# A change to a kernel

A Trainium2 kernel in raw Bass. Each change is traced through the code before it is run; then its result is given, and at the end why.

## The inputs

From the reference program:

~~~python
kernel_name = 'mk_lm_tower_d1_tok_ids1024_r4_afb59c'
~~~

The reference program's inputs, by name, type and shape:

~~~text
x: int32 [8, 512]
L0_tok_embeddings: float32 [8000, 256]
L0_attn_Wk: float32 [256, 256]
L0_attn_bk: float32 [256]
L0_attn_Wq: float32 [256, 256]
L0_attn_bq: float32 [256]
L0_attn_Wv: float32 [256, 256]
L0_attn_bv: float32 [256]
L0_attn_Wbeta: float32 [16, 256]
L0_attn_bbeta: float32 [16]
L0_attn_conv_k: float32 [256, 4]
L0_attn_conv_q: float32 [256, 4]
L0_attn_conv_v: float32 [256, 4]
L0_attn_rms_w: float32 [16]
L0_attn_Wout: float32 [256, 256]
L0_attn_bout: float32 [256]
L0_ffn_router_DE: float32 [256, 8]
L0_ffn_w_in_shared_FD: float32 [512, 256]
L0_ffn_w_out_shared_DF: float32 [256, 512]
L0_ffn_w_swiglu_FD: float32 [512, 256]
L0_ffn_w_in_eDF: float32 [8, 256, 512]
L0_ffn_w_swiglu_eDF: float32 [8, 256, 512]
L0_ffn_w_out_eFD: float32 [8, 512, 256]
~~~

## The kernel

This version passes the check below. Parts that the changes do not touch are left out, as marked.

~~~python
from contextlib import ExitStack
import numpy as np
import concourse.bass as bass
from concourse import mybir
P = 128
B, L, D = 8, 512, 256
H, DH = 16, 16
C = 32
TILES = L // P
NT = B * TILES
CH = P // C
KH = D // P
VOCAB = 8000
E, F = 8, 512
FK = F // P
# ... lines 16 to 21 stand in the diff
U32 = mybir.dt.uint32
ALU = mybir.AluOpType
ACT = mybir.ActivationFunctionType
AX = mybir.AxisListType.X
class Chain:
    def __init__(self, eng, sem, base=0):
        self.eng, self.sem, self.base, self.n = eng, sem, base, 0
    def did(self, ins):
        ins.then_inc(self.sem, 1)
        self.n += 1
        return self.n
    def wait(self, n=None):
        self.eng.wait_ge(self.sem, self.base + (self.n if n is None else n) + 1)
def wait_apart(dve, tick, sem, value):
    dve.wait_ge(sem, value + 1)
    dve.memset(tick, 0.0)
def consts():
    tri = lambda n: n * (n + 1) / 2.0
    p = np.arange(P)
    where, parts, at = {}, [], 0
    def add(name, a):
        nonlocal at
        a = np.asarray(a, np.float64).reshape(P, -1)
        where[name] = (at, a.shape[1])
        parts.append(a)
        at += a.shape[1]
# ... lines 48 to 65 left out
            for t in range(TILES):
                back[:, t, u, m, :] = p[:, None] == (32 * t + H * u + (m * P + p[None, :]) // DH)
    add("to_heads", fwd)
# ... lines 69 to 74 stand in the diff
          where):
    n_dram = nc.dram_tensor("chunk_gram_dram", [B, HP, L, ROW], F32, kind="Internal").ap()
    x_dram = nc.dram_tensor("chunk_inverse_dram", [B, HP, L, ROW], F32, kind="Internal").ap()
    kT_dram = nc.dram_tensor("k_channels_dram", [B, P, KH * L], F32, kind="Internal").ap()
# ... lines 79 to 84 stand in the diff
        def sb(ctx, name, shape, dt=F32):
            return ctx.enter_context(nc.sbuf_tensor(name, shape, dt))
        def ps(ctx, name, shape):
            return ctx.enter_context(nc.psum_tensor(name, shape, F32))
        def sem(ctx, name):
            made.append(ctx.enter_context(nc.semaphore(name)))
            return made[-1]
        def start_at_one():
            with nc.Block() as block:
                @block.sync
                def _(sp):
                    for s in made:
# ... lines 97 to 103 stand in the diff
            return cst[:, a:a + n]
        ident = table("ident")
        headblock = table("headblock")
        with ExitStack() as ctx:
            ids_sb = sb(ctx, "ids_sb", [P, NT], I32)
# ... lines 109 to 118 left out
            xT = sb(ctx, "xT", [P, KH, L])
# ... lines 120 to 130 left out
            neta = sb(ctx, "neta", [P, TILES, H])
            k_tok = sb(ctx, "k_tok", [P, TILES, D])
            v_tok = sb(ctx, "v_tok", [P, TILES, D])
# ... lines 134 to 139 stand in the diff
            p_p = [ps(ctx, f"p_p{i}", [P, L]) for i in range(2)]
            p_g = [ps(ctx, f"p_g{i}", [P, TILES, 2, ROW]) for i in range(4)]
            p_n = [p_g[i][:].rearrange("p t g x -> p (t g x)") for i in range(2)]
# ... lines 143 to 148 stand in the diff
            s_xT = sem(ctx, "xT_ready")
            s_bps = sem(ctx, "beta_summed")
            s_lin = sem(ctx, "beta_biased")
# ... lines 152 to 158 left out
            s_std = sem(ctx, "std_ready")
# ... lines 160 to 178 left out
            CHAIN_A = 6 * (TAPS - 1) + 1 + 2 + 1 + 2 * (C - 1) - 1
            start_at_one()
            with nc.Block() as block:
                @block.sync
                def _(sp):
                    sp.dma_start(ids_sb[:], ids).then_inc(s_ids, 16)
# ... lines 185 to 190 stand in the diff
                        sp.dma_start(qT_dram[b], qT[:].rearrange("p k l -> p (k l)")).then_inc(s_st, 16)
                        sp.wait_ge(s_kt, b * 2 + 3)
                        sp.dma_start(k_dram[b], k_tok[:].rearrange("p t d -> p (t d)")).then_inc(s_st, 16)
                        sp.wait_ge(s_bv, b * 4 + 5)
                        sp.dma_start(bv_dram[b], bv[:].rearrange("p t h u d -> p (t h u d)")).then_inc(s_st, 16)
                        sp.wait_ge(s_inv, b + 1)
                        sp.wait_ge(s_ng, b * 8 + 9)
                        for t in range(TILES):
                            sp.dma_start(n_dram[b, :, t * P:(t + 1) * P, :].rearrange("g p x -> p g x"),
                                         ng[:, t]).then_inc(s_ngst, 16)
                        sp.wait_ge(s_ngst, b * 64 + 65)
                        sp.dma_start(nx[:].rearrange("p i g j -> p (i g j)"),
                                     n_dram[b].rearrange("g (c i) x -> (g c) (i x)", i=C)).then_inc(s_nx, 16)
# ... lines 204 to 213 stand in the diff
                    for t in range(NT):
                        pool.indirect_dma_start(h[:, t, :], None, emb, bass.IndirectOffsetOnAxis(ids_sb[:, t:t + 1].bitcast(U32), 0),
                                                bounds_check=VOCAB - 1, oob_is_err=False).then_inc(s_emb, 16)
                    pool.wait_ge(s_emb, 16 * NT)
                @block.tensor
                def _(pe):
                    pe.wait_ge(s_w, 16 * 6 + 1)
                    with pe.Fori(0, B) as b:
# ... lines 222 to 259 left out
                        for u in range(4):
# ... lines 261 to 266 left out
                            for s in range(4):
                                t, k = 2 * (u % 2) + s // 2, s % 2
                                src = kT[:, k, t * P:(t + 1) * P] if u < 2 else cv[:, 2, k, t * P:(t + 1) * P]
# ... lines 270 to 280 left out
                def _(act):
# ... lines 282 to 284 left out
                    with act.Fori(0, B) as b:
# ... lines 286 to 303 left out
                        for k in range(KH):
                            for e in range(2):
                                a, _n = where["parity"]
                                act.activation(kM[:, k, e, :], kT[:, k, :], ACT.Copy,
                                               scale=cst[:, a + e:a + e + 1]).then_inc(s_km, 1)
# ... lines 309 to 318 left out
                def _(dve):
# ... lines 320 to 333 left out
                    with dve.Fori(0, B) as b:
                        link = Chain(dve, s_chain, b * CHAIN_A)
# ... lines 336 to 343 left out
                        for n in range(6):
# ... lines 345 to 348 left out
                            for j in range(TAPS):
# ... lines 350 to 353 left out
                                else:
                                    link.wait()
                                    ins = dve.scalar_tensor_tensor(cv[:, p, m, :], x, w, cv[:, p, m, :], ALU.mult, ALU.add)
# ... lines 357 to 369 left out
                        for n in range(4):
                            dst = (kT, qT)[n // KH]
# ... lines 372 to 375 left out
                        for u in range(4):
                            t = slice(2 * (u % 2), 2 * (u % 2) + 2)
                            dve.wait_ge(s_kt if u < 2 else s_vt, b * 2 + u % 2 + 2)
                            src = (k_tok if u < 2 else v_tok)[:, t, :].rearrange("p t (h d) -> p t h d", d=DH)
# ... lines 380 to 405 left out
        with ExitStack() as ctx:
# ... lines 407 to 436 left out
            xn = sb(ctx, "xn", [P, D])
            xnT = sb(ctx, "xnT", [P, KH, P])
            score = sb(ctx, "score", [P, E])
# ... lines 440 to 446 stand in the diff
            p_r = ps(ctx, "p_r", [P, L])
            p_acc = ps(ctx, "p_acc", [P, 2, KH, P])
            p_st = [ps(ctx, f"p_st{i}", [P, KH, 2, P]) for i in range(2)]
            p_o = ps(ctx, "p_o", [P, 2, KH, P])
            p_out = ps(ctx, "p_out", [P, L])
            names = ("b_weights", "batch_loaded", "xbd_zeroed", "xbd_loaded0", "xbd_loaded1", "q_masked", "yz_summed", "yz_out",
                     "y_transposed", "yT_ready", "weights_summed", "weights_masked", "state_cleared", "old_reads",
# ... lines 454 to 463 stand in the diff
                def _(sp):
                    for dst, src in ((wout_sb[:], wout), (router_sb[:], router), (bout_sb[:], bout), (rms_sb[:], rms)):
                        sp.dma_start(dst, src).then_inc(S["b_weights"], 16)
                    sp.wait_ge(S["xbd_zeroed"], 2 + 1)
                    with sp.Fori(0, B) as b:
                        sp.wait_ge(S["o_summed"], b * TILES + 1)
                        sp.wait_ge(S["d_summed"], b * TILES + 1)
                        sp.wait_ge(S["q_masked"], b * 4 + 1)
                        for dst, src in ((kT[:].rearrange("p k l -> p (k l)"), kT_dram[b]),
                                         (qT[:].rearrange("p k l -> p (k l)"), qT_dram[b]),
                                         (k_tok[:].rearrange("p t d -> p (t d)"), k_dram[b]),
                                         (bv[:].rearrange("p t h d -> p (t h d)"), bv_dram[b])):
                            sp.dma_start(dst, src).then_inc(S["batch_loaded"], 16)
                        for t in range(TILES):
                            sp.wait_ge(S["yz_summed"], b * TILES + max(t - 1, 0) + 1)
                            for c in range(CH):
                                for g in range(HP):
                                    sp.dma_start(xbd[t % 2][c * C:(c + 1) * C, g, :, c * C:(c + 1) * C],
                                                 x_dram[b, g, t * P + c * C:t * P + (c + 1) * C, :].rearrange(
                                                     "p (e i) -> p e i", e=2)).then_inc(S[f"xbd_loaded{t % 2}"], 16)
                @block.gpsimd
                def _(pool):
                    for i in range(2):
                        pool.memset(xbd[i][:], 0.0).then_inc(S["xbd_zeroed"], 1)
                    pool.wait_ge(S["b_weights"], 64 + 1)
                    with pool.Fori(0, B) as b:
                        def residual(t):
                            pool.wait_ge(S["xn_ready"], b * TILES + t + 1)
                            pool.tensor_tensor(hb[:], h[:, b * TILES + t, :], bout_sb[:], ALU.add).then_inc(S["hb_ready"], 1)
                        for t in range(TILES):
                            if t:
                                residual(t - 1)
                            pool.wait_ge(S["u_ready"], b * NC_BATCH + (t + 1) * CH + 1)
                            pool.wait_ge(S["d_summed"], b * TILES + t + 1)
                            a, _n = where["tri_before"]
                            pool.tensor_tensor(uw[:], u[:], cst[:, a + t:a + t + 1].to_broadcast([P, D]),
                                               ALU.mult).then_inc(S["uw_ready"], 1)
                        residual(TILES - 1)
                @block.tensor
                def _(pe):
                    pe.wait_ge(S["b_weights"], 64 + 1)
                    with pe.Fori(0, B) as b:
                        def tile0(t):
                            return b * TILES + t
# ... lines 508 to 564 left out
                        def new_reads(t):
                            pe.wait_ge(S["od_ready"], tile0(t) + 2)
                            pe.wait_ge(S["weights_masked"], tile0(t) * 4 + 5)
                            for hd in range(H):
                                ins = pe.matmul(p_o[:, 0, hd // 8, (hd % 8) * DH:(hd % 8 + 1) * DH], st[t % 2][:, hd, :],
                                                u[:, hd * DH:(hd + 1) * DH], start=False, stop=(hd == H - 1),
                                                skip_group_check=True)
# ... lines 572 to 581 left out
                            pe.wait_ge(S["score_copied"], tile0(t) + 1)
# ... lines 583 to 590 left out
                        def route(t):
                            pe.wait_ge(S["xnT_ready"], tile0(t) + 2)
                            for k in range(KH):
                                ins = pe.matmul(p_out[:, D:D + E], xnT[:, k, :], router_sb[:, k, :], start=(k == 0), stop=(k == KH - 1))
                            ins.then_inc(S["scored"], 1)
# ... lines 596 to 637 left out
                def _(act):
                    act.wait_ge(S["b_weights"], 64 + 1)
                    with act.Fori(0, B) as b:
                        def tile0(t):
                            return b * TILES + t
# ... lines 643 to 653 left out
                        def od_out(t):
# ... lines 655 to 657 left out
                            act.activation(od[:], p_o[:, 1, :, :].rearrange("p k l -> p (k l)"), ACT.Copy,
                                           scale=cst[:, a + t:a + t + 1]).then_inc(S["od_ready"], 1)
# ... lines 660 to 663 left out
                            act.wait_ge(S["oms_ready"], tile0(t) + 2)
                            act.activation(orms[:], oms[:], ACT.Sqrt).then_inc(S["orms_ready"], 1)
                        def row_sqrt(t):
                            act.wait_ge(S["var_ready"], tile0(t) + 2)
                            act.activation(std[:], rstd[:], ACT.Sqrt).then_inc(S["std_ready"], 1)
                        def oT_out(t):
                            act.wait_ge(S["o_transposed"], tile0(t) + 2)
                            act.activation(oT[:].rearrange("p k l -> p (k l)"), p_tr[:, 0:D], ACT.Copy,
                                           scale=rms_sb[:, 0:1]).then_inc(S["oT_ready"], 1)
# ... lines 673 to 680 left out
                        for k in range(KH):
                            for e in range(2):
                                a, _n = where["parity"]
                                act.activation(qM[:, k, e, :], qT[:, k, :], ACT.Copy,
                                               scale=cst[:, a + e:a + e + 1]).then_inc(S["q_masked"], 1)
# ... lines 686 to 698 left out
                        head_sqrt(TILES - 1)
                        oT_out(TILES - 1)
# ... lines 701 to 708 stand in the diff
                    with dve.Fori(0, B) as b:
                        link = Chain(dve, S["vector_chain_b"], b * CHAIN_B)
                        def tile0(t):
                            return b * TILES + t
                        def update(t, c):
# ... lines 714 to 720 left out
                            dve.tensor_tensor(u[r, :], z_tok[t % 2][r, :], p_r[r, 0:D], ALU.subtract).then_inc(S["u_ready"], 1)
                            dve.wait_ge(S["w_summed"], n + 2)
                            dve.tensor_tensor(w_bd[:], p_acc[:, 0], headblock.unsqueeze(1).to_broadcast([P, KH, P]),
                                              ALU.mult).then_inc(S["w_ready"], 1)
# ... lines 725 to 743 left out
                            dve.tensor_scalar(oms[:], oms[:], 1.0 / DH, 1e-6, ALU.mult, ALU.add).then_inc(S["oms_ready"], 1)
                            dve.wait_ge(S["orms_ready"], tile0(t) + 2)
# ... lines 746 to 749 left out
                        def residual_norm(t):
# ... lines 751 to 755 left out
                            wait_apart(dve, tick[:], link.sem, link.base + link.n)
                            link.did(dve.bn_stats(stats[:], hh))
                            wait_apart(dve, tick[:], link.sem, link.base + link.n)
                            link.did(dve.bn_aggr(mv[:], stats[:]))
                            link.wait()
                            dve.tensor_scalar(rstd[:], mv[:, 1:2], 1e-5, None, ALU.add).then_inc(S["var_ready"], 1)
                            dve.wait_ge(S["std_ready"], tile0(t) + 2)
                            link.did(dve.reciprocal(rstd[:], std[:]))
                            link.wait()
                            dve.tensor_scalar(xn[:], hh, mv[:, 0:1], rstd[:, 0:1], ALU.subtract, ALU.mult).then_inc(S["xn_ready"], 1)
# ... lines 766 to 773 stand in the diff
                            wait_apart(dve, tick[:], link.sem, link.base + link.n)
                            link.did(dve.max_index(best_at[:], best[:], score[:]))
# ... lines 776 to 785 stand in the diff
                        dve.memset(d_bd[:], 0.0).then_inc(S["state_cleared"], 1)
                        for n in range(4):
                            mask(0, n)
                        for t in range(TILES):
# ... lines 790 to 805 left out
                            dve.tensor_tensor(d_bd[:], p_acc[:, 1], headblock.unsqueeze(1).to_broadcast([P, KH, P]),
                                              ALU.mult).then_inc(S["d_ready"], 1)
# ... lines 808 to 810 left out
                            if last:
                                copy_score(t - 1)
                                gate(t - 1)
                        head_norm(TILES - 1)
                        residual_norm(TILES - 1)
# ... lines 816 to 928 stand in the diff
def kernel(**inputs):
    import concourse.bacc as _bacc
    from concourse.bass_utils import run_bass_kernel_spmd as _run
    x = {k: np.asarray(v) for k, v in inputs.items()}
# ... lines 933 to 935 left out
    arrays = {
# ... lines 937 to 946 left out
        "rms": np.tile(x[a + "rms_w"], P // DH).reshape(P, 1),
# ... lines 948 to 960 left out
~~~

## The check

Each version is built for the chip and then run in the instruction-level simulator with its race detector on. The run must end, and the outputs must be finite and agree with the reference within bounds. A version can fail by a data race, a semaphore race, a deadlock, NaN or inf, wrong values, a read of memory that it has not written, or a refusal by the build. The simulator fills memory that was never written with NaN and refuses most reads of bytes that still belong to an earlier tile.

## Change 1, to the kernel above

~~~diff
--- before.py
+++ after.py
@@ -16,6 +16,8 @@
 TAPS = 4
 HP = H // 2
 NC_BATCH = L // C
+TOP = 2
+SLOTS = TOP * B * L // P + E - 1
 ROW = 2 * C
 F32 = mybir.dt.float32
 I32 = mybir.dt.int32
@@ -69,6 +71,10 @@
     add("to_channels", back)
     k = np.arange(C)
     add("unit", np.broadcast_to((k[:, None, None] == k[None, None, :]) * np.ones((1, 2, 1)), (P, C, 2, C)))
+    add("before", p[:, None] < p[None, :])
+    add("ones", np.ones((P, P)))
+    add("slot", np.broadcast_to(np.arange(SLOTS) * P, (P, SLOTS)))
+    add("zeros_nt", np.zeros((P, NT)))
     add("experts", np.broadcast_to(np.arange(E), (P, E)))
     return np.concatenate(parts, 1).astype(np.float32), where
 def build(nc, ids, emb, wqkv, wbeta, wout, router, conv_w, qkv_b, bbeta, bout, rms, const, w_in, w_sw, w_out, out,
@@ -79,6 +85,8 @@
     qT_dram = nc.dram_tensor("q_channels_dram", [B, P, KH * L], F32, kind="Internal").ap()
     k_dram = nc.dram_tensor("k_tokens_dram", [B, P, TILES * D], F32, kind="Internal").ap()
     bv_dram = nc.dram_tensor("beta_kv_dram", [B, P, TILES * 2 * D], F32, kind="Internal").ap()
+    xs_dram = nc.dram_tensor("slots_in_dram", [(SLOTS + 1) * P, D], F32, kind="Internal").ap()
+    ys_dram = nc.dram_tensor("slots_out_dram", [SLOTS * P, D], F32, kind="Internal").ap()
     xn_dram = nc.dram_tensor("ffn_input_dram", [NT, P, D], F32, kind="Internal").ap()
     made = []
     with ExitStack() as top:
@@ -97,7 +105,8 @@
                         sp.sem_inc(s, 1)
             made.clear()
         h = sb(top, "h", [P, NT, D])
-        gates = sb(top, "gates", [P, NT, E])
+        picks = sb(top, "picks", [P, NT, TOP, E])
+        best_score = sb(top, "best_score", [P, NT, TOP])
         cst = sb(top, "cst", [P, const.shape[1]])
         def table(name):
             a, n = where[name]
@@ -134,6 +143,7 @@
             bv = sb(ctx, "bv", [P, TILES, H, 2, DH])
             ng = sb(ctx, "ng", [P, TILES, HP, ROW])
             nx = sb(ctx, "nx", [P, C, 2, C])
+            zero = sb(ctx, "zero", [P, 8, D])
             xt = sb(ctx, "xt", [P, C, 2, C])
             prod = sb(ctx, "prod", [P, (C - 1) * 2 * (C - 1)])
             p_t = [ps(ctx, f"p_t{i}", [P, L]) for i in range(2)]
@@ -143,6 +153,8 @@
             s_ids, s_w, s_zero = (sem(ctx, n) for n in ("ids_in", "weights_in", "h_zeroed"))
             s_emb = ctx.enter_context(nc.semaphore("embedded"))
             s_pad = sem(ctx, "pad_zeroed")
+            s_zero0 = sem(ctx, "zero_ready")
+            s_slots = sem(ctx, "slots_zeroed")
             s_chain = sem(ctx, "vector_chain_a")
             s_xhat = sem(ctx, "xhat_ready")
             s_xtr = sem(ctx, "x_transposed")
@@ -185,6 +197,10 @@
                     for dst, src in ((cst[:], const), (wqkv_sb[:], wqkv), (wbeta_sb[:], wbeta), (conv_sb[:], conv_w),
                                      (qkvb_sb[:], qkv_b), (bbeta_sb[:], bbeta)):
                         sp.dma_start(dst, src).then_inc(s_w, 16)
+                    sp.wait_ge(s_zero0, 2)
+                    with sp.Fori(0, (SLOTS + 1) // 8) as n:
+                        sp.dma_start(xs_dram[bass.ds(n * (8 * P), 8 * P), :].rearrange("(p g) d -> p g d", g=8),
+                                     zero[:]).then_inc(s_slots, 16)
                     with sp.Fori(0, B) as b:
                         sp.wait_ge(s_nrm, b * 4 + 5)
                         sp.dma_start(kT_dram[b], kT[:].rearrange("p k l -> p (k l)")).then_inc(s_st, 16)
@@ -204,10 +220,12 @@
                         sp.wait_ge(s_inv, b + 2)
                         sp.dma_start(x_dram[b].rearrange("g (c i) x -> (g c) (i x)", i=C),
                                      xt[:].rearrange("p i g j -> p (i g j)")).then_inc(s_xst, 16)
+                    sp.wait_ge(s_slots, 16 * ((SLOTS + 1) // 8) + 1)
                     sp.wait_ge(s_st, 64 * B + 1)
                     sp.wait_ge(s_xst, 16 * B + 1)
                 @block.gpsimd
                 def _(pool):
+                    pool.memset(zero[:], 0.0).then_inc(s_zero0, 1)
                     pool.memset(h[:], 0.0).then_inc(s_zero, 1)
                     pool.wait_ge(s_zero, 1 + 1)
                     pool.wait_ge(s_ids, 16 + 1)
@@ -440,7 +458,6 @@
             best = sb(ctx, "best", [P, 8])
             best_at = sb(ctx, "best_at", [P, 8], U32)
             best_f = sb(ctx, "best_f", [P, 2])
-            pick = sb(ctx, "pick", [P, E])
             tick = sb(ctx, "tick", [P, 1])
             p_yz = ps(ctx, "p_yz", [P, H, 2 * DH])
             p_tr = ps(ctx, "p_tr", [P, L])
@@ -454,10 +471,9 @@
                      "od_ready", "r_summed", "u_ready", "w_summed", "w_ready", "uw_ready", "d_summed", "d_ready",
                      "o_summed", "o_ready", "o_squared", "on_ready", "o_transposed", "oT_ready", "out_projected",
                      "hb_ready", "xn_ready", "xn_stored", "xn_transposed", "xnT_ready", "scored", "score_copied",
-                     "oms_ready", "orms_ready", "var_ready", "std_ready", "all_scored", "all_sigmoid", "picked", "vector_chain_b")
+                     "oms_ready", "orms_ready", "var_ready", "std_ready", "vector_chain_b")
             S = {n: sem(ctx, "b_" + n) for n in names}
             CHAIN_B = TILES * (2 + 4 + 5)
-            scores = sb(ctx, 'scores', [P, NT, E])
             start_at_one()
             with nc.Block() as block:
                 @block.sync
@@ -701,8 +717,6 @@
                         row_sqrt(TILES - 1)
                         xnT_out(TILES - 1)
                     act.wait_ge(S["xn_stored"], 16 * NT + 1)
-                    act.wait_ge(S["all_scored"], NT + 1)
-                    act.activation(scores[:], scores[:], ACT.Sigmoid).then_inc(S["all_sigmoid"], 1)
                 @block.vector
                 def _(dve):
                     dve.wait_ge(S["b_weights"], 64 + 1)
@@ -766,8 +780,6 @@
                         def copy_score(t):
                             dve.wait_ge(S["scored"], tile0(t) + 2)
                             dve.tensor_copy(score[:], p_out[:, D:D + E]).then_inc(S["score_copied"], 1)
-                            dve.wait_ge(S["score_copied"], tile0(t) + 2)
-                            dve.tensor_copy(scores[:, b * TILES + t, :], score[:]).then_inc(S["all_scored"], 1)
                         def gate(t):
                             wait_apart(dve, tick[:], S["score_copied"], tile0(t) + 1)
                             link.did(dve.max(best[:], score[:]))
@@ -776,10 +788,10 @@
                             link.wait()
                             link.did(dve.tensor_copy(best_f[:], best_at[:, 0:2]))
                             link.wait()
-                            link.did(dve.tensor_scalar(pick[:], table("experts"), best_f[:, 0:1], None, ALU.is_equal))
-                            link.wait()
-                            link.did(dve.scalar_tensor_tensor(gates[:, b * TILES + t, :], table("experts"), best_f[:, 1:2],
-                                                              pick[:], ALU.is_equal, ALU.add))
+                            for k in range(TOP):
+                                link.did(dve.tensor_scalar(picks[:, b * TILES + t, k, :], table("experts"), best_f[:, k:k + 1],
+                                                           None, ALU.is_equal))
+                            dve.tensor_copy(best_score[:, b * TILES + t, :], best[:, 0:TOP])
                         dve.wait_ge(S["old_reads"], b * TILES + 1)
                         dve.wait_ge(S["r_summed"], b * NC_BATCH + 1)
                         dve.memset(w_bd[:], 0.0)
@@ -816,113 +828,338 @@
                         copy_score(TILES - 1)
                         gate(TILES - 1)
                         assert link.n == CHAIN_B, link.n
-                    dve.wait_ge(S["all_sigmoid"], 1 + 1)
-                    dve.wait_ge(S["vector_chain_b"], B * CHAIN_B + 1)
-                    dve.tensor_tensor(gates[:], gates[:], scores[:], ALU.mult).then_inc(S["picked"], 1)
-                    dve.wait_ge(S["picked"], 1 + 1)
         with ExitStack() as ctx:
-            NE = E + 1
-            wi = sb(ctx, "wi", [P, NE, KH, F])
-            ws = sb(ctx, "ws", [P, NE, KH, F])
-            wo = sb(ctx, "wo", [P, NE, FK, D])
-            xn = sb(ctx, "xn_c", [P, D])
-            xnT = sb(ctx, "xnT_c", [P, KH, P])
-            act_sb = [sb(ctx, f"act{i}", [P, F]) for i in range(2)]
+            SHARED = E
+            HALF = NT // 2
+            wi = sb(ctx, "wi", [P, E + 1, KH, F])
+            ws = sb(ctx, "ws", [P, E + 1, KH, F])
+            wo = sb(ctx, "wo", [P, E + 1, FK, D])
+            x_in = [sb(ctx, f"x_in{i}", [P, D]) for i in range(2)]
+            xT = [sb(ctx, f"xT_c{i}", [P, KH, P]) for i in range(2)]
+            silu = [sb(ctx, f"silu{i}", [P, F]) for i in range(2)]
             hid = [sb(ctx, f"hid{i}", [P, F]) for i in range(2)]
             hidT = [sb(ctx, f"hidT{i}", [P, FK, P]) for i in range(2)]
-            gate1 = sb(ctx, "gate1", [P, NE])
-            res = sb(ctx, "res", [P, D])
-            p_i = [ps(ctx, f"p_i{i}", [P, F]) for i in range(2)]
-            p_s = [ps(ctx, f"p_s{i}", [P, F]) for i in range(2)]
-            p_h = [ps(ctx, f"p_h{i}", [P, FK, P]) for i in range(2)]
+            y_sb = [sb(ctx, f"y_sb{i}", [P, D]) for i in range(2)]
+            rows = [sb(ctx, f"rows{i}", [P, 2, TOP, D]) for i in range(2)]
+            at = [sb(ctx, f"at{i}", [P, 2, TOP], U32) for i in range(2)]
+            x_rows = sb(ctx, "x_rows", [P, 4, D])
+            gate = sb(ctx, "gate", [P, NT, TOP])
+            slot_of = sb(ctx, "slot_of", [P, NT, TOP], U32)
+            expert_of = sb(ctx, "expert_of", [P, SLOTS], I32)
+            count = sb(ctx, "count", [P, NT, E])
+            total = sb(ctx, "total", [P, NT, E])
+            upto = sb(ctx, "upto", [P, E, NT])
+            place = sb(ctx, "place", [P, NT, E])
+            chosen = sb(ctx, "chosen", [P, NT, TOP, E])
+            slot_f = sb(ctx, "slot_f", [P, NT, TOP])
+            padded_i = sb(ctx, "padded_i", [P, E], I32)
+            padded = sb(ctx, "padded", [P, E])
+            end = sb(ctx, "end", [P, E])
+            base = sb(ctx, "base", [P, E])
+            past = sb(ctx, "past", [P, SLOTS, E])
+            past_n = sb(ctx, "past_n", [P, SLOTS])
+            tick = sb(ctx, "tick_c", [P, 1])
             p_x = ps(ctx, "p_x", [P, KH, P])
+            p_i = ps(ctx, "p_i", [P, F])
+            p_s = ps(ctx, "p_s", [P, F])
+            p_h = ps(ctx, "p_h", [P, FK, P])
             p_y = ps(ctx, "p_y", [P, D])
-            names = ("w", "x", "xtr", "xT", "up", "silu", "hid", "htr", "hidT", "down", "gate", "res", "out", "one")
-            S = {n: sem(ctx, "c_" + n) for n in names}
+            p_c = ps(ctx, "p_c", [P, 2, NT * E])
+            s_w = sem(ctx, "c_weights")
+            s_w_shared = sem(ctx, "c_weights_shared")
+            FFN = ("x_loaded0", "x_loaded1", "x_turned", "xT_ready", "mid_summed", "sw_summed", "silu_ready", "hid_ready",
+                   "hid_turned", "hidT_ready", "y_summed", "y_out")
+            def turn_x(pe, S, c, i, pair):
+                pe.wait_ge(S[f"x_loaded{i}"], pair * 16 + 17)
+                pe.wait_ge(S["xT_ready"], c + 1)
+                for k in range(KH):
+                    ins = pe.transpose(p_x[:, k, :], x_in[i][:, k * P:(k + 1) * P], ident)
+                ins.then_inc(S["x_turned"], 1)
+            def up_mid(pe, S, c, i, e):
+                pe.wait_ge(S["xT_ready"], c + 2)
+                pe.wait_ge(S["silu_ready"], c + 1)
+                for k in range(KH):
+                    ins = pe.matmul(p_i[:], xT[i][:, k, :], wi[:, e, k, :], start=(k == 0), stop=(k == KH - 1))
+                ins.then_inc(S["mid_summed"], 1)
+            def up_sw(pe, S, c, i, e):
+                pe.wait_ge(S["hid_ready"], c + 1)
+                for k in range(KH):
+                    ins = pe.matmul(p_s[:], xT[i][:, k, :], ws[:, e, k, :], start=(k == 0), stop=(k == KH - 1))
+                ins.then_inc(S["sw_summed"], 1)
+            def turn_hid(pe, S, c, i):
+                pe.wait_ge(S["hid_ready"], c + 2)
+                pe.wait_ge(S["hidT_ready"], c + 1)
+                for f in range(FK):
+                    ins = pe.transpose(p_h[:, f, :], hid[i][:, f * P:(f + 1) * P], ident)
+                ins.then_inc(S["hid_turned"], 1)
+            def down(pe, S, c, i, e):
+                pe.wait_ge(S["hidT_ready"], c + 2)
+                pe.wait_ge(S["y_out"], c + 1)
+                for f in range(FK):
+                    ins = pe.matmul(p_y[:], hidT[i][:, f, :], wo[:, e, f, :], start=(f == 0), stop=(f == FK - 1))
+                ins.then_inc(S["y_summed"], 1)
+            def xT_out(act, S, c, i):
+                act.wait_ge(S["x_turned"], c + 2)
+                act.copy(xT[i][:], p_x[:]).then_inc(S["xT_ready"], 1)
+            def silu_out(act, S, c, i):
+                act.wait_ge(S["mid_summed"], c + 2)
+                act.activation(silu[i][:], p_i[:], ACT.Silu).then_inc(S["silu_ready"], 1)
+            def hidT_out(act, S, c, i):
+                act.wait_ge(S["hid_turned"], c + 2)
+                act.copy(hidT[i][:], p_h[:]).then_inc(S["hidT_ready"], 1)
+            def hid_out(dve, S, c, i):
+                dve.wait_ge(S["silu_ready"], c + 2)
+                dve.wait_ge(S["sw_summed"], c + 2)
+                dve.tensor_tensor(hid[i][:], p_s[:], silu[i][:], ALU.mult).then_inc(S["hid_ready"], 1)
+            def shared_pe(pe, S, c):
+                turn_x(pe, S, c, 0, c // 2 if isinstance(c, int) else S["pair"])
+                turn_x(pe, S, c + 1, 1, S["pair"])
+                up_mid(pe, S, c, 0, SHARED)
+                up_sw(pe, S, c, 0, SHARED)
+                up_mid(pe, S, c + 1, 1, SHARED)
+                turn_hid(pe, S, c, 0)
+                up_sw(pe, S, c + 1, 1, SHARED)
+                down(pe, S, c, 0, SHARED)
+                turn_hid(pe, S, c + 1, 1)
+                down(pe, S, c + 1, 1, SHARED)
+            def shared_act(act, S, c):
+                xT_out(act, S, c, 0)
+                xT_out(act, S, c + 1, 1)
+                silu_out(act, S, c, 0)
+                silu_out(act, S, c + 1, 1)
+                hidT_out(act, S, c, 0)
+                hidT_out(act, S, c + 1, 1)
+            def shared_add(dve, S, c, t):
+                dve.wait_ge(S["y_summed"], c + 2)
+                dve.tensor_tensor(h[:, t, :], p_y[:], h[:, t, :], ALU.add).then_inc(S["y_out"], 1)
+            S = {n: sem(ctx, "c1_" + n) for n in FFN + ("counted", "chain", "gates_ready", "rows_in", "rows_ready",
+                                                        "routed")}
+            s_scat = [ctx.enter_context(nc.semaphore(f"scattered{i}")) for i in range(2)]
             start_at_one()
             with nc.Block() as block:
                 @block.sync
                 def _(sp):
                     for dst, src in ((wi, w_in), (ws, w_sw), (wo, w_out)):
-                        for e in range(NE):
-                            sp.dma_start(dst[:, e], src[e]).then_inc(S["w"], 16)
-                    with sp.Fori(0, NT) as t:
-                        sp.wait_ge(S["xtr"], t + 1)
-                        sp.dma_start(xn[:], xn_dram[t]).then_inc(S["x"], 16)
-                        sp.wait_ge(S["res"], t + 2)
-                        sp.dma_start(out[t], res[:]).then_inc(S["out"], 16)
-                    sp.wait_ge(S["out"], 16 * NT + 1)
+                        sp.dma_start(dst[:, SHARED], src[SHARED]).then_inc(s_w_shared, 16)
+                    with sp.Fori(0, NT // 4) as j:
+                        sp.wait_ge(S["x_turned"], j * 2 + 1)
+                        for i in range(2):
+                            sp.dma_start(x_in[i][:], xn_dram[j * 2 + i]).then_inc(S[f"x_loaded{i}"], 16)
+                        sp.wait_ge(S["rows_ready"], j * 8 + 1)
+                        sp.dma_start(x_rows[:], xn_dram[bass.ds(j * 4, 4)].rearrange("t p d -> p t d")).then_inc(S["rows_in"], 16)
                 @block.tensor
                 def _(pe):
-                    pe.wait_ge(S["w"], 16 * 3 * NE + 1)
-                    with pe.Fori(0, NT) as t:
-                        pe.wait_ge(S["x"], t * 16 + 17)
-                        for k in range(KH):
-                            ins = pe.transpose(p_x[:, k, :], xn[:, k * P:(k + 1) * P], ident)
-                        ins.then_inc(S["xtr"], 1)
-                        pe.wait_ge(S["xT"], t + 2)
-                        for s in range(NE + 2):
-                            if s < NE:
-                                if s >= 2:
-                                    pe.wait_ge(S["silu"], t * NE + s - 1 + 1)
-                                    pe.wait_ge(S["hid"], t * NE + s - 1 + 1)
-                                else:
-                                    pe.wait_ge(S["hid"], t * NE + 1)
-                                for w, p in ((wi, p_i), (ws, p_s)):
-                                    for k in range(KH):
-                                        ins = pe.matmul(p[s % 2][:], xnT[:, k, :], w[:, s, k, :], start=(k == 0), stop=(k == KH - 1))
-                                    ins.then_inc(S["up"], 1)
-                            if 1 <= s <= NE:
-                                e = s - 1
-                                pe.wait_ge(S["hid"], t * NE + e + 2)
-                                pe.wait_ge(S["hidT"], t * NE + max(e - 1, 0) + 1)
-                                for f in range(FK):
-                                    ins = pe.transpose(p_h[e % 2][:, f, :], hid[e % 2][:, f * P:(f + 1) * P], ident)
-                                ins.then_inc(S["htr"], 1)
-                            if s >= 2:
-                                e = s - 2
-                                if e == 0:
-                                    pe.wait_ge(S["res"], t + 1)
-                                pe.wait_ge(S["hidT"], t * NE + e + 2)
-                                for f in range(FK):
-                                    ins = pe.matmul(p_y[:], hidT[e % 2][:, f, :], wo[:, e, f, :], start=(e == 0 and f == 0),
-                                                    stop=(e == NE - 1 and f == FK - 1))
-                                ins.then_inc(S["down"], 1)
+                    pe.wait_ge(S["counted"], 2)
+                    for n, what in enumerate(("before", "ones")):
+                        ins = pe.matmul(p_c[:, n, :], table(what), count[:].rearrange("p t e -> p (t e)"), start=(n == 0),
+                                        stop=True, skip_group_check=True)
+                    ins.then_inc(S["counted"], 1)
+                    pe.wait_ge(s_w_shared, 49)
+                    with pe.Fori(0, NT // 4) as j:
+                        shared_pe(pe, {**S, "pair": j}, j * 2)
                 @block.scalar
                 def _(act):
-                    with act.Fori(0, NT) as t:
-                        act.wait_ge(S["gate"], t + 2)
-                        act.wait_ge(S["xtr"], t + 2)
-                        act.wait_ge(S["down"], t * NE + 1)
-                        act.copy(xnT[:], p_x[:]).then_inc(S["xT"], 1)
-                        for s in range(NE + 1):
-                            if s < NE:
-                                act.wait_ge(S["up"], (t * NE + s) * 2 + 2)
-                                act.wait_ge(S["hid"], t * NE + max(s - 1, 0) + 1)
-                                act.activation(act_sb[s % 2][:], p_i[s % 2][:], ACT.Silu,
-                                               scale=gate1[:, s:s + 1]).then_inc(S["silu"], 1)
-                            if s >= 1:
-                                e = s - 1
-                                act.wait_ge(S["htr"], t * NE + e + 2)
-                                act.wait_ge(S["down"], t * NE + max(e - 1, 0) + 1)
-                                act.copy(hidT[e % 2][:], p_h[e % 2][:]).then_inc(S["hidT"], 1)
+                    act.activation(gate[:], best_score[:], ACT.Sigmoid).then_inc(S["gates_ready"], 1)
+                    for dst, src in ((wi, w_in), (ws, w_sw), (wo, w_out)):
+                        for e in range(E):
+                            act.dma_start(dst[:, e], src[e]).then_inc(s_w, 16)
+                    with act.Fori(0, NT // 4) as j:
+                        shared_act(act, S, j * 2)
                 @block.vector
                 def _(dve):
-                    dve.memset(gate1[:, E:NE], 1.0).then_inc(S["one"], 1)
-                    dve.wait_ge(S["one"], 1 + 1)
-                    with dve.Fori(0, NT) as t:
-                        dve.wait_ge(S["silu"], t * NE + 1)
-                        dve.tensor_copy(gate1[:, 0:E], gates[:, t, :]).then_inc(S["gate"], 1)
-                        dve.wait_ge(S["gate"], t + 2)
-                        for e in range(NE):
-                            dve.wait_ge(S["silu"], t * NE + e + 2)
-                            dve.wait_ge(S["up"], (t * NE + e) * 2 + 3)
-                            dve.wait_ge(S["htr"], t * NE + max(e - 1, 0) + 1)
-                            dve.scalar_tensor_tensor(hid[e % 2][:], p_s[e % 2][:], gate1[:, e:e + 1], act_sb[e % 2][:],
-                                                     ALU.mult, ALU.mult).then_inc(S["hid"], 1)
-                        dve.wait_ge(S["down"], t * NE + NE + 1)
-                        dve.wait_ge(S["out"], t * 16 + 1)
-                        dve.tensor_tensor(res[:], p_y[:], h[:, t, :], ALU.add).then_inc(S["res"], 1)
+                    link = Chain(dve, S["chain"])
+                    dve.tensor_tensor(count[:], picks[:, :, 0, :], picks[:, :, 1, :], ALU.add).then_inc(S["counted"], 1)
+                    dve.wait_ge(S["counted"], 3)
+                    link.did(dve.tensor_copy(total[:].rearrange("p t e -> p (t e)"), p_c[:, 1, :]))
+                    link.wait()
+                    for e in range(E):
+                        link.did(dve.tensor_tensor_scan(upto[:, e, :], total[:, :, e], table("zeros_nt"), 0.0, ALU.add, ALU.add))
+                    link.wait()
+                    link.did(dve.tensor_scalar(padded_i[:], upto[:, :, NT - 1], float(P - 1), None, ALU.add))
+                    link.wait()
+                    link.did(dve.tensor_scalar(padded_i[:], padded_i[:], 7, 7, ALU.arith_shift_right, ALU.logical_shift_left))
+                    link.wait()
+                    link.did(dve.tensor_copy(padded[:], padded_i[:]))
+                    link.wait()
+                    link.did(dve.tensor_tensor_scan(end[:], padded[:], table("zeros_nt")[:, 0:E], 0.0, ALU.add, ALU.add))
+                    link.wait()
+                    link.did(dve.tensor_tensor(base[:], end[:], padded[:], ALU.subtract))
+                    link.did(dve.tensor_tensor(place[:], upto[:].rearrange("p e t -> p t e"), total[:], ALU.subtract))
+                    link.wait()
+                    link.did(dve.tensor_tensor(place[:], place[:], base[:].unsqueeze(1).to_broadcast([P, NT, E]), ALU.add))
+                    link.wait()
+                    link.did(dve.tensor_tensor(place[:].rearrange("p t e -> p (t e)"), p_c[:, 0, :],
+                                               place[:].rearrange("p t e -> p (t e)"), ALU.add))
+                    link.wait()
+                    for k in range(TOP):
+                        link.did(dve.tensor_tensor(chosen[:, :, k, :], picks[:, :, k, :], place[:], ALU.mult))
+                    link.wait()
+                    link.did(dve.tensor_reduce(slot_f[:], chosen[:], AX, ALU.add))
+                    link.wait()
+                    link.did(dve.tensor_copy(slot_of[:], slot_f[:]))
+                    link.did(dve.tensor_tensor(past[:], table("slot").unsqueeze(2).to_broadcast([P, SLOTS, E]),
+                                               end[:].unsqueeze(1).to_broadcast([P, SLOTS, E]), ALU.is_ge))
+                    link.wait()
+                    link.did(dve.tensor_reduce(past_n[:], past[:], AX, ALU.add))
+                    link.wait()
+                    link.did(dve.tensor_scalar(past_n[:], past_n[:], float(E - 1), None, ALU.min))
+                    link.wait()
+                    link.did(dve.tensor_copy(expert_of[:], past_n[:]))
+                    link.wait()
+                    dve.wait_ge(S["gates_ready"], 2)
+                    with dve.Fori(0, NT // 4) as j:
+                        def scatter_rows(q):
+                            if q == 0:
+                                dve.wait_ge(S["rows_in"], j * 16 + 17)
+                            dve.tensor_copy(at[q][:], slot_of[:, bass.ds(j * 4 + q * 2, 2), :]).then_inc(S["routed"], 1)
+                            for t in range(2):
+                                for k in range(TOP):
+                                    dve.tensor_scalar(rows[q][:, t, k, :], x_rows[:, 2 * q + t, :],
+                                                            gate[:, j * 4 + 2 * q + t, k:k + 1], None,
+                                                            ALU.mult).then_inc(S["rows_ready"], 1)
+                        scatter_rows(0)
+                        hid_out(dve, S, j * 2, 0)
+                        scatter_rows(1)
+                        hid_out(dve, S, j * 2 + 1, 1)
+                        for i in range(2):
+                            shared_add(dve, S, j * 2 + i, j * 2 + i)
+                        for q in range(2):
+                            dve.wait_ge(s_scat[q], j * 64 + 64)
+                @block.gpsimd
+                def _(pool):
+                    for j in range(NT // 4):
+                        for q in range(2):
+                            pool.wait_ge(S["routed"], j * 2 + q + 2)
+                            pool.wait_ge(S["rows_ready"], j * 8 + 4 * q + 5)
+                            for t in range(2):
+                                for k in range(TOP):
+                                    pool.indirect_dma_start(xs_dram, bass.IndirectOffsetOnAxis(at[q][:, t, k:k + 1], 0),
+                                                            rows[q][:, t, k, :], None).then_inc(s_scat[q], 16)
+                    for q in range(2):
+                        pool.wait_ge(s_scat[q], NT // 4 * 64)
+            S = {n: sem(ctx, "c2_" + n) for n in FFN + ("y_stored0", "y_stored1")}
+            start_at_one()
+            with nc.Block() as block:
+                @block.sync
+                def _(sp):
+                    for i in range(2):
+                        sp.dma_start(x_in[i][:], xs_dram[i * P:(i + 1) * P, :]).then_inc(S[f"x_loaded{i}"], 16)
+                    def store_y(c, i):
+                        sp.wait_ge(S["y_out"], c + 2)
+                        sp.dma_start(ys_dram[bass.ds(c * P, P), :], y_sb[i][:]).then_inc(S[f"y_stored{i}"], 16)
+                    with sp.Fori(0, SLOTS // 2) as j:
+                        for i in range(2):
+                            s = j * 2 + 1 + i
+                            sp.wait_ge(S["x_turned"], s + 1)
+                            sp.dma_start(x_in[i][:], xs_dram[bass.ds((s + 1) * P, P), :]).then_inc(S[f"x_loaded{i}"], 16)
+                            store_y(s - 1, i)
+                    store_y(SLOTS - 1, 0)
+                    for i in range(2):
+                        sp.wait_ge(S[f"y_stored{i}"], 16 * ((SLOTS + 1 - i) // 2) + 1)
+                        sp.wait_ge(S[f"x_loaded{i}"], 16 * (SLOTS // 2 + 1) + 1)
+                @block.tensor
+                def _(pe):
+                    pe.wait_ge(s_w, 16 * 3 * E + 1)
+                    def expert(s):
+                        return pe.value_load(expert_of[0:1, bass.ds(s, 1)], min_val=0, max_val=E - 1)
+                    turn_x(pe, S, 0, 0, 0)
+                    first = expert(0)
+                    up_mid(pe, S, 0, 0, first)
+                    up_sw(pe, S, 0, 0, first)
+                    turn_x(pe, S, 1, 1, 0)
+                    with pe.Fori(0, SLOTS // 2) as j:
+                        for i in range(2):
+                            s, now, old = j * 2 + 1 + i, (1 + i) % 2, i
+                            e = expert(s)
+                            up_mid(pe, S, s, now, e)
+                            turn_hid(pe, S, s - 1, old)
+                            up_sw(pe, S, s, now, e)
+                            turn_x(pe, S, s + 1, old, j + 1)
+                            down(pe, S, s - 1, old, expert(s - 1))
+                    turn_hid(pe, S, SLOTS - 1, 0)
+                    down(pe, S, SLOTS - 1, 0, expert(SLOTS - 1))
+                @block.scalar
+                def _(act):
+                    xT_out(act, S, 0, 0)
+                    silu_out(act, S, 0, 0)
+                    xT_out(act, S, 1, 1)
+                    with act.Fori(0, SLOTS // 2) as j:
+                        for i in range(2):
+                            s, now, old = j * 2 + 1 + i, (1 + i) % 2, i
+                            silu_out(act, S, s, now)
+                            hidT_out(act, S, s - 1, old)
+                            xT_out(act, S, s + 1, old)
+                    hidT_out(act, S, SLOTS - 1, 0)
+                @block.vector
+                def _(dve):
+                    def y_out(c, i, pair):
+                        dve.wait_ge(S["y_summed"], c + 2)
+                        dve.wait_ge(S[f"y_stored{i}"], pair * 16 + 1)
+                        dve.tensor_copy(y_sb[i][:], p_y[:]).then_inc(S["y_out"], 1)
+                    hid_out(dve, S, 0, 0)
+                    with dve.Fori(0, SLOTS // 2) as j:
+                        for i in range(2):
+                            s, now, old = j * 2 + 1 + i, (1 + i) % 2, i
+                            hid_out(dve, S, s, now)
+                            y_out(s - 1, old, j)
+                    y_out(SLOTS - 1, 0, SLOTS // 2)
+            S = {n: sem(ctx, "c3_" + n) for n in FFN + ("routed", "rows_used", "added", "out_ready", "stored")}
+            s_gath = [ctx.enter_context(nc.semaphore(f"gathered{i}")) for i in range(2)]
+            start_at_one()
+            with nc.Block() as block:
+                @block.sync
+                def _(sp):
+                    with sp.Fori(0, NT // 4) as j:
+                        sp.wait_ge(S["x_turned"], j * 2 + 1)
+                        for i in range(2):
+                            sp.dma_start(x_in[i][:], xn_dram[HALF + j * 2 + i]).then_inc(S[f"x_loaded{i}"], 16)
+                        for q in range(2):
+                            sp.wait_ge(S["out_ready"], j * 2 + q + 2)
+                            sp.dma_start(out[bass.ds(j * 4 + 2 * q, 2)].rearrange("t p d -> p t d"),
+                                         h[:, bass.ds(j * 4 + 2 * q, 2), :]).then_inc(S["stored"], 16)
+                    sp.wait_ge(S["stored"], 16 * NT // 2 + 1)
+                @block.tensor
+                def _(pe):
+                    with pe.Fori(0, NT // 4) as j:
+                        shared_pe(pe, {**S, "pair": j}, j * 2)
+                @block.scalar
+                def _(act):
+                    with act.Fori(0, NT // 4) as j:
+                        shared_act(act, S, j * 2)
+                @block.vector
+                def _(dve):
+                    with dve.Fori(0, NT // 4) as j:
+                        def route(q):
+                            dve.wait_ge(S["rows_used"], j * 2 + q + 1)
+                            dve.tensor_copy(at[q][:], slot_of[:, bass.ds(j * 4 + q * 2, 2), :]).then_inc(S["routed"], 1)
+                        def join(q):
+                            dve.wait_ge(s_gath[q], j * 64 + 64)
+                            tiles = h[:, bass.ds(j * 4 + 2 * q, 2), :]
+                            dve.tensor_tensor(rows[q][:, :, 0, :], rows[q][:, :, 0, :], rows[q][:, :, 1, :],
+                                              ALU.add).then_inc(S["added"], 1)
+                            dve.wait_ge(S["added"], j * 2 + q + 2)
+                            dve.wait_ge(S["y_out"], j * 2 + 3)
+                            dve.tensor_tensor(tiles, rows[q][:, :, 0, :], tiles, ALU.add).then_inc(S["out_ready"], 1)
+                        for q in range(2):
+                            dve.tensor_copy(at[q][:], slot_of[:, bass.ds(j * 4 + q * 2, 2), :]).then_inc(S["routed"], 1)
+                        for i in range(2):
+                            hid_out(dve, S, j * 2 + i, i)
+                        for i in range(2):
+                            shared_add(dve, S, j * 2 + i, HALF + j * 2 + i)
+                        for q in range(2):
+                            join(q)
+                @block.gpsimd
+                def _(pool):
+                    for j in range(NT // 4):
+                        for q in range(2):
+                            if j:
+                                pool.wait_ge(S["out_ready"], j * 2 + q)
+                            pool.wait_ge(S["routed"], j * 2 + q + 2)
+                            for t in range(2):
+                                for k in range(TOP):
+                                    pool.indirect_dma_start(rows[q][:, t, k, :], None, ys_dram,
+                                                            bass.IndirectOffsetOnAxis(at[q][:, t, k:k + 1], 0)
+                                                            ).then_inc(s_gath[q], 16)
 def lay_out(a):
     k, n = a.shape
     return np.ascontiguousarray(a.reshape(k // P, P, n).transpose(1, 0, 2))
~~~

### Trace

1. Hunks in order.
- Constants TOP and SLOTS.
- Tables "before", "ones", "slot", "zeros_nt".
- DRAM `xs_dram`, `ys_dram`.
- `gates` becomes `picks` and `best_score`.
- Phase A gains `zero`, `s_zero0`, `s_slots`, a zeroing loop and one final wait.
- Phase B drops `pick`, `scores`, the sigmoid tail and three semaphores; `gate(t)` changes.
- Phase C is rewritten as three blocks: c1 (shared expert for tiles 0..15, routing, scatter), c2 (71 expert slots), c3 (shared expert for tiles 16..31, gather, output). It has new buffers, six PSUM tensors and new semaphores.

2. Sizes. SLOTS = 2*8*512//128 + 7 = 71. The worst sum of ceil(n_e/128) with sum n_e = 8192 over 8 experts is 64+7 = 71, so every token has a slot. Zeroing runs 72//8 = 9 trips of 1024 rows, 9216 = 72*128, all of `xs_dram`. The closing wait 16*9+1 = 145 matches 9 DMAs over a start of 1. `zero` is written before `sp.wait_ge(s_zero0, 2)`. Padding rows are therefore finite.

3. Phase B chain. The old gate linked max, max_index, copy, pick and gates, 5 in all. The new one links max, max_index, copy and two picks, also 5, so `assert link.n == CHAIN_B` holds. `best_score` copies `best[:, 0:TOP]` after link waits that cover the max. Could the next `dve.max(best[:])` overwrite it early? The next `residual_norm` has chained, waited Vector instructions behind the copy, so the read has finished. The removed tail waits belonged to `scores` and `gates`, which are gone. The last picks are read in a later `nc.Block`, after `start_at_one()`; the text of the block exit is not printed.

4. Mathematics. The old code computed silu(g*xi)*(g*xs). The new code scales the row by `gate` before the scatter, and both up projections are linear, so the product is the same. Scores are the sigmoids of the two best logits, in the same order as `best_at`.

5. Placement. `table("before")` as the stationary operand gives the sum over p < i; "ones" gives the tile total. The first matmul uses `start=True`, the second `start=False` on disjoint columns of `p_c`. By the Trainium skill's PSUM page the cleared bits make the second overwrite, so both halves are right. `counted` goes 1, 2 (Vector), 3 (Tensor), and the waits at 2 and 3 fit. The scan gives inclusive sums over tiles; subtracting `total` makes them exclusive. `padded_i` = (n+127)>>7<<7 in int32. `end - padded` is the base. All values stay below 9216, exact in fp32. Each dependent step has a `link.wait()`, and `past` reads `end` waited earlier. Only one PSUM input appears in the `place` addition. Expert of slot s = number of ends <= 128s, clamped to 7.

6. c1 scatter. `s_scat` starts at 0; four DMAs per q give 64. j=0: routed 2 and 3, rows_ready 5 and 9, Vector waits 64. j=3: routed 8 and 9, rows_ready 29 and 33, wait 256. j=7: routed 16 and 17, wait 512, and the pool's last wait is 512. Is `at[q]` or `rows[q]` overwritten under a scatter? `dve.wait_ge(s_scat[q], j * 64 + 64)` ends each trip, so no. `x_rows` is reloaded after `rows_ready >= j*8+1`, which covers all eight reads, and `rows_in` 16j+17 matches. Destination rows are unique, so scatters in flight touch different rows. `gates_ready` is awaited before `gate` is read.

7. Shared pipeline, j=0. Tensor does turn 0, turn 1 (xT_ready 2), mid 0, sw 0, mid 1 (silu 2), turn_hid 0 (hid 2), sw 1, down 0, turn_hid 1, down 1 (y_out 2). Scalar and Vector orders agree with it: Vector does hid 0, scatter, hid 1, add 0, add 1. No cycle appears. At j=7, c=14,15 and x_loaded needs 129, which is 8 loads. Shared weights: 3 DMAs, 49.

8. Buffer reuse. `silu[i]` for c is written after mid_summed c+2; that matmul follows up_sw(c-1), which waited `hid_ready >= c`, so hid c-2 has read it. `hid[i]` is guarded by up_sw(c), which follows turn_hid(c-2). `hidT[i]` is guarded by turn_hid(c), issued after down(c-2). `xT[i]` is guarded by x_turned, behind the earlier up_sw. The Tensor page says matmuls complete in program order, which supports these guards.

9. c2. Loads 0 and 1 come first. Trip j=0,i=0: s=1, x_turned 2, load slot 2; turn_x(2) needs x_loaded0 33. Scalar does xT 0, silu 0, xT 1, silu 1, hidT 0, xT 2, as Tensor needs. A middle trip, j=17,i=0: s=35, store 34 from `y_sb[0]`, waiting y_stored0 273 before reuse = 17 earlier stores. Last, j=34,i=1: s=70, load slot 71, which the zeroing made. The final waits are y_stored0 577, y_stored1 561, x_loaded 577 each, and all counts match. Routed weights: 24 DMAs, 385. `value_load` reads int32 `expert_of`, bounded 0..7.

10. c3. `route(q)` and its `rows_used` wait are never called. Does that leave `at[q]` open? The preceding trip's `join(q)` waited `s_gath[q]` fully, so its readers are done. Pool waits `out_ready >= j*2+q`, which is join q of trip j-1, before refilling `rows[q]`. Join handles tiles 4j..4j+3, while shared additions have reached 17+2j; at j=7 both are 31, and `y_out >= j*2+3` orders them. Stores: 16 DMAs, wait 257. Every `ys_dram` row was written in c2.

11. Space. Phase C: weights 110592, `h` 32768, picks and scores 2304, work tiles 18432, rows and x_rows 12288, routing about 9900, near 186300 bytes before `cst`. The 208 KiB limit leaves about 26690 bytes for `cst`. Printed tables give 2048 floats each for "unit" and "to_channels"; the size of "to_heads" is left out, so the total cannot be formed. PSUM: four 2 KiB tensors plus `p_x` and `p_y` of 1 KiB. If small tensors take a bank each, six banks are used. `p_x` stands before `p_i`, so packing without bank alignment would make `p_i` straddle; the printed lines do not show the placement.

12. Weighing. No printed wait, count or index fails. The riskiest access is the c3 join into `h` tiles 30 and 31 at j=7, closed by `dve.wait_ge(S["y_out"], j * 2 + 3)`. The remaining risks are allocation, the shift pair in one instruction, and how the detector sees overlapping scatters. The forecast is a pass.

Verdict before the run: it passes the check (chance of passing: 73 in 100).

### Result

The version passed the check.

## Why change 1 passed

A near version failed with a data race:

~~~text
RaceCondition: Single-core race (core 0)
READ(tick_c) without proper synchronization with prior op WRITE(tick_c) which is Pool instruction #114, but this READ is only synchronized with Pool instructions through #113.
Prior Instruction I-3820 :  PL TensorTensor wait:S[c1_rows_ready]>=R[Pool_tmp_3816] out=[dt.float32@tick_c_set:[[1, 128], [1, 1]]] in=[dt.float32@tick_c_set:[[1, 128], [1, 1]], dt.float32@tick_c_set:[[1, 128], [1, 1]]] op=AluOpType.mult 
Current Instruction I-3837 :  PL TensorTensor wait:S[c1_rows_ready]>=R[Pool_tmp_3833] out=[dt.float32@tick_c_set:[[1, 128], [1, 1]]] in=[dt.float32@tick_c_set:[[1, 128], [1, 1]], dt.float32@tick_c_set:[[1, 128], [1, 1]]] op=AluOpType.mult 
~~~

From that version to this one (the hunks that bear on the fault; one other is left out):

~~~diff
--- before.py
+++ after.py
@@ -933,7 +933,5 @@
                 dve.wait_ge(S["y_summed"], c + 2)
                 dve.tensor_tensor(h[:, t, :], p_y[:], h[:, t, :], ALU.add).then_inc(S["y_out"], 1)
-            def pool_step(pool):
-                return pool.tensor_tensor(tick[:], tick[:], tick[:], ALU.mult)
-            S = {n: sem(ctx, "c1_" + n) for n in FFN + ("counted", "chain", "gates_ready", "rows_in", "rows_ready", "scattered_set", "ticking",
+            S = {n: sem(ctx, "c1_" + n) for n in FFN + ("counted", "chain", "gates_ready", "rows_in", "rows_ready",
                                                         "routed")}
             s_scat = [ctx.enter_context(nc.semaphore(f"scattered{i}")) for i in range(2)]
@@ -1014,11 +1012,10 @@
                             if q == 0:
                                 dve.wait_ge(S["rows_in"], j * 16 + 17)
-                            dve.wait_ge(S["scattered_set"], j * 2 + q + (0 if q else 1))
                             dve.tensor_copy(at[q][:], slot_of[:, bass.ds(j * 4 + q * 2, 2), :]).then_inc(S["routed"], 1)
                             for t in range(2):
                                 for k in range(TOP):
-                                    ins = dve.tensor_scalar(rows[q][:, t, k, :], x_rows[:, 2 * q + t, :],
-                                                            gate[:, j * 4 + 2 * q + t, k:k + 1], None, ALU.mult)
-                            ins.then_inc(S["rows_ready"], 1)
+                                    dve.tensor_scalar(rows[q][:, t, k, :], x_rows[:, 2 * q + t, :],
+                                                            gate[:, j * 4 + 2 * q + t, k:k + 1], None,
+                                                            ALU.mult).then_inc(S["rows_ready"], 1)
                         scatter_rows(0)
                         hid_out(dve, S, j * 2, 0)
@@ -1027,20 +1024,18 @@
                         for i in range(2):
                             shared_add(dve, S, j * 2 + i, j * 2 + i)
+                        for q in range(2):
+                            dve.wait_ge(s_scat[q], j * 64 + 64)
                 @block.gpsimd
                 def _(pool):
-                    pool.memset(tick[:], 0.0).then_inc(S["ticking"], 1)
-                    pool.wait_ge(S["ticking"], 2)
-                    with pool.Fori(0, NT // 4) as j:
+                    for j in range(NT // 4):
                         for q in range(2):
                             pool.wait_ge(S["routed"], j * 2 + q + 2)
-                            pool.wait_ge(S["rows_ready"], j * 2 + q + 2)
-                            pool_step(pool)
+                            pool.wait_ge(S["rows_ready"], j * 8 + 4 * q + 5)
                             for t in range(2):
                                 for k in range(TOP):
                                     pool.indirect_dma_start(xs_dram, bass.IndirectOffsetOnAxis(at[q][:, t, k:k + 1], 0),
                                                             rows[q][:, t, k, :], None).then_inc(s_scat[q], 16)
-                        for q in range(2):
-                            pool.wait_ge(s_scat[q], j * 64 + 64)
-                            pool_step(pool).then_inc(S["scattered_set"], 1)
+                    for q in range(2):
+                        pool.wait_ge(s_scat[q], NT // 4 * 64)
             S = {n: sem(ctx, "c2_" + n) for n in FFN + ("y_stored0", "y_stored1")}
             start_at_one()
@@ -1156,9 +1151,9 @@
                 @block.gpsimd
                 def _(pool):
-                    with pool.Fori(0, NT // 4) as j:
+                    for j in range(NT // 4):
                         for q in range(2):
-                            pool.wait_ge(S["out_ready"], j * 2 + 1)
+                            if j:
+                                pool.wait_ge(S["out_ready"], j * 2 + q)
                             pool.wait_ge(S["routed"], j * 2 + q + 2)
-                            pool_step(pool)
                             for t in range(2):
                                 for k in range(TOP):
~~~

The likeliest place to break was the reuse of `at[q]` and `rows[q]` while scatters still read them. In c1 the Vector trip ends with `dve.wait_ge(s_scat[q], j * 64 + 64)`: four DMAs of 16 per trip give 64 at j=0 and 512 at j=7, so the full count has arrived before the next write.

The near version relayed that fact through Pool. `pool_step` read and wrote `tick`, and within a trip nothing made the q=1 step wait for the q=0 step. Across trips the Vector wait on `scattered_set` did order them. The message names exactly this: I-3837 reads `tick_c`, written by I-3820 (Pool #114), while synchronized only through #113. They are likely the q=0 and q=1 steps. `S["rows_ready"]` orders Vector work, not the earlier Pool write.

This version deletes `pool_step` and `scattered_set`. In the two edited blocks Pool issues only waits and indirect DMAs, so no Pool compute result needs ordering. Each scaling now increments `rows_ready`, and 8j+4q+5 covers every row of its group.

The rule is the message's: program order on Pool does not order a read after a write. The GPSIMD page states the hazard for partitions another core wrote. Both instructions show the same 128-partition operand and the products go unused, so harm on a chip from this pair is unlikely; not run.

The trace in hindsight. Step 6 decided it, closing `at[q]` and `rows[q]` with the Vector wait on `s_scat`; its values 64, 256 and 512 recount correctly. It never remarked that Pool runs no compute in those loops, which is what separates this version from the near one.

Step 7 is false in "Vector does hid 0, scatter, hid 1": the code runs `scatter_rows(0)`, then hid 0, `scatter_rows(1)`, hid 1. The leading scatter waits only for `rows_in`, so no cycle follows.

Step 3 leaned on the unprinted block exit, and step 11 on the unprinted size of `cst` and on PSUM placement. The pass settles that the build accepts the space, the banks and the paired shifts, and that the detector accepts the scatters.

To carry over. When Pool waits for DMAs on behalf of another engine, check whether it also runs compute instructions that reuse one buffer, since each needs a wait or an explicit drain that covers the earlier one. If the consumer waits on the DMA semaphore directly, recount the per-trip total against the wait.
